# A change to a kernel

A Trainium2 kernel in raw Bass. Each change is traced through the code before it is run; then its result is given, and at the end why.

## The inputs

From the reference program:

~~~python
kernel_name = 'mk_adaln_attn_ffn_d1_seqx_r8_b8c92d'
~~~

The reference program's inputs, by name, type and shape:

~~~text
x: float32 [128, 32, 512]
cond_128: float32 [128, 128]
fside_S_0: float32 [32]
L0_cond_W0: float32 [128, 128]
L0_cond_b0: float32 [128]
L0_cond_W1: float32 [128, 128]
L0_cond_b1: float32 [128]
L0_cond_W2: float32 [128, 8]
L0_cond_b2: float32 [8]
L0_cond_weight: float32 [8, 32, 32, 1]
L0_cond_bias_k: float32 [8, 32]
L0_attn_in_proj_w: float32 [10304, 512]
L0_attn_conv_weight: float32 [6144, 4]
L0_attn_conv_bias: float32 [6144]
L0_attn_dt_bias: float32 [64]
L0_attn_A_log: float32 [64]
L0_attn_D: float32 [64]
L0_attn_norm_weight: float32 [4096]
L0_attn_out_proj_w: float32 [512, 4096]
L0_cond2_weight: float32 [32, 8, 9]
L0_cond2_c_weight: float32 [32, 128]
L0_ffn_qweight: int32 [8, 512, 16]
L0_ffn_lut4: float32 [512, 16]
L0_ffn_lut8: float32 [512, 256]
L0_ffn_bias: float32 [512]
~~~

## The kernel

This version passes the check below. Parts that the changes do not touch are left out, as marked.

~~~python
from contextlib import ExitStack
import concourse.bass as bass
from concourse import mybir
F32 = mybir.dt.float32
F32R = mybir.dt.float32r
BF16 = mybir.dt.bfloat16
I32 = mybir.dt.int32
ALU = mybir.AluOpType
ACT = mybir.ActivationFunctionType
AX = mybir.AxisListType
ds = bass.ds
P = 128
NB, L, DM = 128, 32, 512
TOK = NB * L
BLK = 512
NBLK = TOK // BLK
TT = BLK // P
BT = P // L
KC = DM // P
H, HP, NS, G = 64, 64, 128, 8
INNER = H * HP
GN = G * NS
CONV = INNER + 2 * GN
HG = H // G
GI = INNER // G
CT = GI // P
TAPS = 4
EPS = 1e-5
NEXP = 8
NCODE = 256
OT = DM // P
NIT = G * NBLK
CPI = NCODE // NIT
KW = 9
R = 4
NQ = (KW - 1 + R - 1) // R + 1
XW = DM + R * (NQ - 1)
CG = 8
NCBQ = KW * R
MASK_T2 = 64.0 * 64.0 * (1.0 + 2.0 ** -23)
DECAY_FLOOR = -200.0
LOGA_CAP = 85.0
PASSES = ((0, 0), (0, 1), (1, 0))
NCV = 2 + CT
NWC = NCV + CT + KC
C4 = 16 // NBLK
SEGB = TT * HG * L // 512
NSTAGE = 4
PREP = 8
PROJ_BANK = (0, 1, 2, 0, 1, 2, 0, 1, 2, 0)
class Shared:
    pass
def stage1(nc, a, sh):
    with ExitStack() as ctx:
        def sb(name, shape, dt=F32):
            return ctx.enter_context(nc.sbuf_tensor(name, shape, dt))
        def sem(name):
            return ctx.enter_context(nc.semaphore(name))
# ... lines 59 to 100 left out
        p_mlp = ctx.enter_context(nc.psum_tensor("p_mlp", [P, 512], F32))
        p_agg = [ctx.enter_context(nc.psum_tensor(f"p_agg{u}", [P, 512], F32)) for u in range(2)]
        p_wdt = ctx.enter_context(nc.psum_tensor("p_wdt", [P, 512], F32))
        p_h = [ctx.enter_context(nc.psum_tensor(f"p_h{u}", [P, 512], F32)) for u in range(2)] + p_agg
        p_dt = [ctx.enter_context(nc.psum_tensor(f"p_dt{u}", [P, 512], F32)) for u in range(2)]
# ... lines 106 to 129 left out
        with nc.Block() as block:
# ... lines 131 to 148 left out
                def load_x(j, u):
                    sp.dma_start(xb[u][:, :, :], x_blk[ds(j, 1)].rearrange("o p t d -> p (o t) d")).then_inc(s_x[u], 16)
# ... lines 151 to 179 left out
            def _(pool):
# ... lines 181 to 191 left out
                pool.iota(sh.code_no[:, :], pattern=[[1, NCODE]], base=0, channel_multiplier=0,
                          allow_small_or_imprecise_dtypes=True).then_inc(s_const, 1)
                pool.memset(sh.mask_cb[:, :], 1.0).then_inc(s_const, 1)
                pool.memset(sh.mask_gt[:, :], 1.0).then_inc(s_const, 1)
# ... lines 196 to 206 left out
                pool.memset(sh.neg_half[:, :], -0.5).then_inc(s_const, 1)
                pool.memset(sh.ones[:, :], 1.0).then_inc(s_const, 1)
                pool.memset(w4[:, :, :], 0.0).then_inc(s_const, 1)
                pool.memset(sh.w8[:, :, :], 0.0).then_inc(s_const, 1)
# ... lines 211 to 219 left out
            def _(pe):
# ... lines 221 to 227 left out
                pe.wait_ge(s_dve, 2)
                pe.matmul(p_mlp[:, 160:160 + L], cond_t[:, :], cw_t[:, :], start=True, stop=True).then_inc(s_pe, 1)
                pe.matmul(p_mlp[:, 256:256 + NB], w0[:, :], cond_t[:, :], start=True, stop=True).then_inc(s_pe, 1)
                pe.wait_ge(s_act, 2)
                pe.matmul(p_mlp[:, 384:384 + NB], w1[:, :], h1[:, :], start=True, stop=True).then_inc(s_pe, 1)
                pe.wait_ge(s_act, 3)
                pe.matmul(p_mlp[:, 192:192 + NEXP], h2[:, :], w2[:, :], start=True, stop=True).then_inc(s_pe, 1)
                pe.wait_ge(s_dve, 7)
                pe.transpose(p_agg[0][0:NEXP, 0:NB], att[:, :], sh.ident[:, :]).then_inc(s_pe, 1)
                pe.wait_ge(s_dve, 8)
                for u in range(2):
                    pe.matmul(p_agg[u][:, :], att_t[:, :], experts[:, u * 512:(u + 1) * 512], start=True, stop=True)
                pe.matmul(p_mlp[:, 208:208 + L], att_t[:, :], bias_k[:, :], start=True, stop=True).then_inc(s_pe, 1)
                pe.wait_ge(s_mix, 16 * (BT + 1))
                with pe.Fori(0, NBLK // 2) as jj:
                    def mix_chunk(u, k):
                        j = 2 * jj + u
                        pe.wait_ge(s_lo, KC * j + k + 1)
                        for t in range(TT):
                            pe.matmul(p_h[k][:, t * P:(t + 1) * P], xb[u][:, t, k * P:(k + 1) * P],
                                      mix[:, ds(TT * j + t, 1), :].rearrange("p o n -> p (o n)"),
                                      start=(t == 0), stop=False, skip_group_check=True)
                        pe.matmul(p_h[k][:, :], ones_row[:, :], aggb_row[:, ds(BLK * j, BLK)],
                                  start=False, stop=True, skip_group_check=True).then_inc(s_hp, 1)
                    def dt_block(u):
                        j = 2 * jj + u
                        pe.wait_ge(s_lo, KC * (j + 1) + KC)
                        pe.wait_ge(s_dtpos, j + 1)
                        for n, (l, r) in enumerate(PASSES):
                            for k in range(KC):
                                ins = pe.matmul(p_dt[u][0:H, :], wdt_t[:, l, k, :], ht[u][:, r, k, :],
                                                start=(n == 0 and k == 0), stop=(n == 2 and k == KC - 1))
                        ins.then_inc(s_dtp, 1)
# ... lines 261 to 292 left out
                    def high(u, k):
                        act.wait_ge(s_hp, KC * (2 * jj + u) + k + 1)
                        act.activation(ht[u][:, 0, k, :], p_h[k][:, :], ACT.Copy).then_inc(s_hi, 1)
                    def softplus_log(u):
                        j = 2 * jj + u
                        act.wait_ge(s_dtp, j + 1)
                        act.wait_ge(s_dtsp, j + 1)
                        act.activation(sp_e[:, :], p_dt[u][0:H, :], ACT.Abs, bias=dtb[:, :]).then_inc(s_dtabs, 1)
                        act.wait_ge(s_dtabs, j + 1)
                        act.activation(sp_e[:, :], sp_e[:, :], ACT.Exp, scale=-1.0).then_inc(s_dtexp, 1)
                        act.wait_ge(s_dtexp, 2 * j + 1)
                        act.activation(sp_e[:, :], sp_e[:, :], ACT.Ln, bias=1.0).then_inc(s_dtexp, 1)
# ... lines 305 to 313 left out
            def _(dve):
                plane = bits[:, :, :].rearrange("p (t n w) s -> p t n (w s)", t=OT, n=4)
                def take_bits(half, first, last):
                    for s in range(first, last):
                        ins = dve.tensor_scalar(bits[:, :, s].rearrange("p (t n) -> p t n", t=OT),
                                                qw[:, :, 4 * half:4 * half + 4, :].rearrange("p t n w -> p t (n w)"), s, 1,
                                                ALU.logical_shift_right, ALU.bitwise_and)
                    ins.then_inc(s_bits, 1)
# ... lines 322 to 335 left out
                dve.wait_ge(s_dve, 4)
                dve.tensor_reduce(nmax[:, :], logit[:, :], axis=AX.X, op=ALU.max, negate=True).then_inc(s_dve, 1)
                dve.wait_ge(s_act, 4)
                dve.reciprocal(erec[:, :], esum[:, :]).then_inc(s_dve, 1)
                dve.wait_ge(s_dve, 6)
                dve.tensor_scalar(att[:, :], att[:, :], erec[:, :], None, ALU.mult).then_inc(s_dve, 1)
                dve.wait_ge(s_pe, 7)
                dve.tensor_copy(att_t[:, :], p_agg[0][0:NEXP, 0:NB]).then_inc(s_dve, 1)
# ... lines 344 to 373 left out
                dve.wait_ge(s_neg, 3)
                dve.tensor_scalar(sh.neg_a[:, :], sh.neg_a[:, :], -1.0, None, ALU.mult).then_inc(s_neg, 1)
                dve.wait_ge(s_bits, n + 1)
                with dve.Fori(0, NBLK // 2) as jj:
                    picked = [0]
                    def pick4(count):
                        for _ in range(count):
                            n = picked[0]
                            picked[0] += 1
                            dve.wait_ge(s_w4, 2 * C4 * OT * jj + n + 1)
                            dve.tensor_scalar(pick[:, n % 2, :], code4[:, n % OT, :], sh.code_no[:, ds(2 * C4 * jj + n // OT, 1)],
                                              lut4[:, n % OT, ds(2 * C4 * jj + n // OT, 1)], ALU.is_equal, ALU.mult).then_inc(s_pick, 1)
                    def low(u, k):
                        dve.wait_ge(s_hi, KC * (2 * jj + u) + k + 1)
                        dve.tensor_tensor(ht[u][:, 1, k, :], p_h[k][:, :], ht[u][:, 0, k, :].bitcast(F32), ALU.subtract).then_inc(s_lo, 1)
                    def softplus(u):
                        j = 2 * jj + u
                        blk = dt_t[:, ds(BLK * j, BLK)]
                        dve.wait_ge(s_dtabs, j + 1)
                        dve.tensor_scalar(blk, p_dt[u][0:H, :], dtb[:, :], 0.0, ALU.add, ALU.max).then_inc(s_dtpos, 1)
                        pick4(1)
                        dve.wait_ge(s_dtexp, 2 * j + 2)
                        dve.wait_ge(s_dtpos, j + 3)
                        dve.tensor_tensor(blk, blk, sp_e[:, :], ALU.add).then_inc(s_dtsp, 1)
                    for u in range(2):
                        for k in range(KC):
                            if u and k == 2:
                                softplus(0)
                            low(u, k)
                            pick4(2 if k < 2 else 1)
                    softplus(1)
                    pick4(2 * C4 * OT - picked[0])
# ... lines 406 to 410 left out
def stage2(nc, a, sh):
    with ExitStack() as ctx:
        def sb(name, shape, dt=F32):
            return ctx.enter_context(nc.sbuf_tensor(name, shape, dt))
        def sem(name):
            return ctx.enter_context(nc.semaphore(name))
        stage = [sb(f"stage{n}", [P, DM]) for n in range(NSTAGE)]
        wt = sb("wt", [P, NCV + CT, 2, KC, P], F32R)
        wot = sb("wot", [P, 2, CT, DM], F32R)
        wnext = sb("wnext", [P, 2, 2, DM], F32R)
        cvw = sb("cvw", [P, NCV, TAPS])
        cvb = sb("cvb", [P, NCV])
        dsk = sb("dsk", [P, CT])
        nw = sb("nw", [P, CT])
        ht = sb("ht", [P, 2, KC, BLK], F32R)
        acc = sb("acc", [P, TT, DM])
        xc = sb("xc", [P, NCV, BLK])
        z = sb("z", [P, CT, BLK])
        y = sb("y", [P, CT, BLK])
        gy = sb("gy", [P, 2, CT, BLK], F32R)
        adt = sb("adt", [P, TT, HG])
        adts = sb("adts", [P, 2, TT * HG], F32R)
        segr = sb("segr", [P, 2, TT * HG, L], F32R)
        decay = y[:, CT // 2:, :].rearrange("p c n -> p (c n)").rearrange("p (t h l) -> p t h l", t=TT, h=HG)
        cbm = sb("cbm", [P, TT, P])
        dtx = sb("dtx", [P, TT, GI])
        m = sb("m", [P, TT, HG, P])
        rv = sb("rv", [P, TT])
        r = sb("r", [P, TT])
        pick = sb("pick8", [P, 2, DM])
        warm = sb("warm", [P, 1])
        bank = [ctx.enter_context(nc.psum_tensor(f"bank{n}", [P, 512], F32)) for n in range(8)]
        XT, SEG, CB, YB, OUT, SSQ, NEXT = (3, 4), (5, 7), 6, (6, 7), (2, 3, 4, 5), 6, (3, 4)
        s_stage = [sem(f"s2_stage{n}") for n in range(NSTAGE)]
        s_wps = sem("s2_wps")
        s_whi = sem("s2_whi")
        s_wlo = sem("s2_wlo")
        s_raw = [sem(f"s2_raw{u}") for u in range(2)]
        s_nps = sem("s2_nps")
        s_nhi = sem("s2_nhi")
        s_nlo = sem("s2_nlo")
        s_nst = sem("s2_nst")
        s_wt = [sem(f"s2_wt{n}") for n in range(NCV + CT)]
        s_wot = sem("s2_wot")
        s_cvp = sem("s2_conv_params")
# ... lines 456 to 462 left out
        s_conv = sem("s2_conv")
        s_silu = sem("s2_silu")
        s_z = sem("s2_z")
        s_adt = sem("s2_adt")
        s_segr = sem("s2_segr")
        s_seg = sem("s2_seg")
        s_exp = sem("s2_exp")
        s_xt = sem("s2_xt")
        s_dtx = sem("s2_dtx")
        s_cb = sem("s2_cb")
        s_cbm = sem("s2_cbm")
        s_m = sem("s2_m")
        s_yp = sem("s2_yp")
        s_y = sem("s2_y")
# ... lines 477 to 488 left out
        NCP, NDP = 6, 3
        NPJ = NCV + CT
        with nc.Block() as block:
            @block.sync
            def _(sp):
# ... lines 494 to 501 left out
                def load_h(j):
                    sp.dma_start(ht[:, :, :, :].rearrange("p a k n -> p (a k n)").bitcast(F32), sh.h_d[j]).then_inc(s_ht, 16)
                def load_conv_params(g):
                    for lo, n, c0 in ((0, 1, INNER + g * NS), (1, 1, INNER + GN + g * NS), (2, CT, g * GI)):
                        sp.dma_start(cvw[:, lo:lo + n, :], cw[ds(c0, n * P), :].rearrange("(c p) k -> p c k", p=P)).then_inc(s_cvp, 16)
                        sp.dma_start(cvb[:, lo:lo + n], cb[ds(c0, n * P), :].rearrange("(c p) o -> p (c o)", p=P)).then_inc(s_cvp, 16)
                def load_d_norm(g):
                    for u in range(2):
                        sp.dma_start(dsk[u * HP:(u + 1) * HP, :], d_v[u, ds(g, 1), :].to_broadcast([HP, CT])).then_inc(s_dnp, 16)
                    sp.dma_start(nw[:, :], nw_v[ds(g, 1)].rearrange("o p c -> p (o c)")).then_inc(s_dnp, 16)
                def rows_of(n, g):
                    if n >= NPJ:
                        return w_out[(n - NPJ) * P:(n - NPJ + 1) * P, ds(g * GI, GI)]
                    first = ([2 * INNER + g * NS, 2 * INNER + GN + g * NS] + [INNER + g * GI + c * P for c in range(CT)]
                             + [g * GI + c * P for c in range(CT)])
                    return w_in[ds(first[n], P), :]
                def next_chunks(j):
                    return 2 + j, (j % 2 if j < NBLK - KC else NPJ + j - (NBLK - KC))
                def load_raw(g, j):
                    for u, n in enumerate(next_chunks(j)):
                        sp.dma_start(stage[u][:, :], rows_of(n, g)).then_inc(s_raw[u], 16)
                def step(g, j, resid, last):
# ... lines 524 to 532 left out
                    if turn:
                        for n in range(NPJ - 1):
# ... lines 535 to 537 left out
                            if n == NCV:
                                sp.wait_ge(s_conv, NCV * (it + 1))
                                load_conv_params(nxt)
                    sp.wait_ge(s_nlo, 2 * it + 2)
# ... lines 542 to 579 left out
                for j in range(NBLK):
                    step(G - 1, j, acc_v, True)
                sp.wait_ge(s_accst, 16 * NIT + 16)
                sp.wait_ge(s_nst, 32 * NIT + 32)
            @block.gpsimd
            def _(pool):
                pool.sem_inc(s_segr, 2)
                pool.sem_inc(s_w8, 2)
                with pool.Fori(0, NIT) as it:
                    added = [0]
                    def add8(count=1):
                        for _ in range(count):
                            n = added[0]
                            added[0] += 1
                            pool.wait_ge(s_pick, CPI * OT * it + n + 1)
                            pool.wait_ge(s_w8, CPI * OT * it + n + 2)
                            pool.tensor_tensor(sh.w8[:, n % OT, :], sh.w8[:, n % OT, :], pick[:, n % 2, :], ALU.add).then_inc(s_w8, 1)
                    def low(c):
                        pool.wait_ge(s_uhi, CT * it + c + 1)
                        pool.tensor_tensor(gy[:, 1, c, :], z[:, c, :], gy[:, 0, c, :].bitcast(F32), ALU.subtract).then_inc(s_ulo, 1)
                    add8(4)
                    for half in range(2):
                        pool.wait_ge(s_adt, 4 * it + 3 + half)
                        pool.wait_ge(s_seg, SEGB * it + SEGB)
                        pool.tensor_tensor(segr[:, half, :, :], adts[:, half, :].bitcast(F32).unsqueeze(2).to_broadcast([P, TT * HG, L]),
                                           sh.mask_le[:, :].unsqueeze(1).to_broadcast([P, TT * HG, L]), ALU.mult).then_inc(s_segr, 1)
                    add8(4)
                    low(0)
                    low(1)
                    add8(2)
                    low(2)
                    low(3)
                    add8(2)
                    pool.wait_ge(s_rv, it + 2)
                    pool.tensor_tensor(r[:, :], rv[:, :], sh.neg_half[:, 0:TT], ALU.pow).then_inc(s_r, 1)
                    add8(CPI * OT - added[0])
            @block.tensor
            def _(pe):
                pe.sem_inc(s_seg, SEGB)
                for n in range(NWC):
                    slot = n % NSTAGE
# ... lines 621 to 623 left out
                    for k in range(KC):
                        ins = pe.transpose(bank[n % PREP][:, k * P:(k + 1) * P], stage[slot][:, k * P:(k + 1) * P], sh.ident[:, :])
                    ins.then_inc(s_wps, 1)
                pe.wait_ge(s_wlo, NWC)
                with pe.Fori(0, G) as g:
                    with pe.Fori(0, NBLK) as j:
                        it = NBLK * g + j
                        def project(n):
                            pe.wait_ge(s_wt[n], 16 * g + 16)
                            pb = bank[PROJ_BANK[n]]
                            for q, (l, rr) in enumerate(PASSES):
                                for k in range(KC):
                                    ins = pe.matmul(pb[:, :], wt[:, n, l, k, :], ht[:, rr, k, :],
                                                    start=(q == 0 and k == 0), stop=(q == 2 and k == KC - 1))
                            ins.then_inc(s_proj, 1)
                        def turn_x(t):
                            for c in range(CT):
                                ins = pe.transpose(bank[XT[t % 2]][:, c * P:(c + 1) * P], xc[:, 2 + c, t * P:(t + 1) * P], sh.ident[:, :])
                            ins.then_inc(s_xt, 1)
                        def scan(c):
                            for u in range(2):
                                for t in range(TT):
                                    if c == 0 and u == 0:
                                        pe.wait_ge(s_m, TT * it + t + 1)
                                    h = 2 * c + u
                                    ins = pe.matmul(bank[YB[c % 2]][u * HP:(u + 1) * HP, t * P:(t + 1) * P], dtx[:, t, h * HP:(h + 1) * HP],
                                                    m[:, t, h, :], start=True, stop=True)
                            ins.then_inc(s_yp, 1)
                        pe.wait_ge(s_ht, 16 * it + 16)
                        for n in range(NCV):
                            if n == 0:
                                pe.wait_ge(s_z, CT * it + CT)
                            elif n == 2:
                                pe.wait_ge(s_acc, TT * it + 1)
                            elif n >= 3:
                                pe.wait_ge(s_conv, NCV * it + n - 2)
                            project(n)
                        pe.wait_ge(s_segr, 2 * it + 4)
                        pe.wait_ge(s_acc, TT * it + TT)
                        pe.wait_ge(s_y, CT * it + CT)
                        for q in range(SEGB):
                            for half in range(2):
                                ins = pe.matmul(bank[SEG[q]][:, :], sh.mask_gtr[:, :],
                                                segr[:, half, q * 2 * HG:(q + 1) * 2 * HG, :].rearrange("p h l -> p (h l)"),
                                                start=(half == 0), stop=(half == 1))
                            ins.then_inc(s_seg, 1)
                        pe.wait_ge(s_conv, NCV * it + 4)
                        project(NCV)
                        pe.wait_ge(s_silu, NCV * it + 2)
                        pe.wait_ge(s_rv, it + 1)
                        for t in range(TT):
                            ins = pe.matmul(bank[CB][:, t * P:(t + 1) * P], xc[:, 0, t * P:(t + 1) * P], xc[:, 1, t * P:(t + 1) * P],
                                            start=True, stop=True)
                        ins.then_inc(s_cb, 1)
                        pe.wait_ge(s_silu, NCV * it + NCV)
                        for t in range(TT):
                            if t >= 2:
                                pe.wait_ge(s_dtx, TT * it + t - 1)
                            turn_x(t)
                        for c in (1, 2):
                            pe.wait_ge(s_conv, NCV * it + 4 + c)
                            project(NCV + c)
                        for u in range(2):
                            pe.wait_ge(s_raw[u], 16 * it + 16)
                            pe.wait_ge(s_dtx, TT * it + 3 + u)
                            for k in range(KC):
                                ins = pe.transpose(bank[NEXT[u]][:, k * P:(k + 1) * P], stage[u][:, k * P:(k + 1) * P], sh.ident[:, :])
                            ins.then_inc(s_nps, 1)
                        pe.wait_ge(s_cbm, it + 1)
                        scan(0)
                        pe.wait_ge(s_exp, SEGB * it + SEGB)
                        scan(1)
                        pe.wait_ge(s_z, CT * it + CT + 1)
                        project(NCV + 3)
                        for c in (2, 3):
                            pe.wait_ge(s_y, CT * it + CT + c - 1)
                            scan(c)
                        pe.wait_ge(s_z, CT * it + CT + 3)
                        pe.wait_ge(s_nlo, 2 * it + 2)
                        pe.wait_ge(s_wot, 16 * KC * g + 16 * KC)
                        for c in range(CT):
                            if c == CT - 2:
                                pe.wait_ge(s_y, CT * it + CT + 3)
                                pe.wait_ge(s_sqsum, (CT - 1) * (it + 1))
                                for t in range(TT):
                                    ins = pe.matmul(bank[SSQ][:, t * P:(t + 1) * P], y[:, 0, t * P:(t + 1) * P], sh.ones[:, :],
                                                    start=True, stop=True)
                                ins.then_inc(s_ssq, 1)
                            pe.wait_ge(s_ulo, CT * it + c + 1)
                            for t in range(TT):
                                for q, (l, rr) in enumerate(PASSES):
                                    ins = pe.matmul(bank[OUT[t]][:, :], gy[:, l, c, t * P:(t + 1) * P], wot[:, rr, c, :],
                                                    start=(c == 0 and q == 0), stop=(c == CT - 1 and q == 2))
                                if c == CT - 1:
                                    ins.then_inc(s_out, 1)
            @block.scalar
            def _(act):
                act.sem_inc(s_z, CT)
                for n in range(NWC):
                    act.wait_ge(s_wps, n + 1)
                    if n < NPJ:
                        act.activation(wt[:, n, 0, :, :].rearrange("p k c -> p (k c)"), bank[n % PREP][:, :], ACT.Copy).then_inc(s_whi, 1)
                    else:
                        k = n - NPJ
                        act.activation(wot[:, 0, :, k * P:(k + 1) * P], bank[n % PREP][:, :].rearrange("p (c d) -> p c d", c=CT),
                                       ACT.Copy).then_inc(s_whi, 1)
                with act.Fori(0, G) as g:
                    with act.Fori(0, NBLK) as j:
                        it = NBLK * g + j
                        def silu(n):
                            act.wait_ge(s_conv, NCV * it + n + 1)
                            act.activation(xc[:, n, :], xc[:, n, :], ACT.Silu).then_inc(s_silu, 1)
                        def gate(c):
                            act.wait_ge(s_proj, NPJ * it + NCV + c + 1)
                            act.activation(z[:, c, :], bank[PROJ_BANK[NCV + c]][:, :], ACT.Silu).then_inc(s_z, 1)
                        def high(c):
                            act.wait_ge(s_u, CT * it + c + 1)
                            act.activation(gy[:, 0, c, :], z[:, c, :], ACT.Copy).then_inc(s_uhi, 1)
                            act.activation(y[:, c, :], y[:, c, :], ACT.Square).then_inc(s_sq, 1)
                        act.activation(warm[:, :], sh.ones[:, 0:1], ACT.Silu)
                        for n in range(NCV):
                            act.wait_ge(s_proj, NPJ * it + n + 1)
                            if n == 0:
                                act.wait_ge(s_cvp, 16 * NCP * g + 16 * NCP)
                            act.activation(xc[:, n, :], bank[PROJ_BANK[n]][:, :], ACT.Identity, bias=cvb[:, n:n + 1],
                                           scale=cvw[:, n, TAPS - 1:TAPS]).then_inc(s_tap, 1)
                            if n:
                                silu(n - 1)
                        silu(NCV - 1)
                        gate(0)
                        for q in range(SEGB):
                            act.wait_ge(s_seg, SEGB * it + SEGB + q + 1)
                            act.activation(decay[:, 2 * q:2 * q + 2, :, :].rearrange("p t h l -> p (t h l)"),
                                           bank[SEG[q]][:, :], ACT.Exp).then_inc(s_exp, 1)
                        gate(1)
                        gate(2)
                        for u in range(2):
                            act.wait_ge(s_nps, 2 * it + u + 1)
                            act.wait_ge(s_nst, 32 * it + 32)
                            act.activation(wnext[:, u, 0, :], bank[NEXT[u]][:, :], ACT.Copy).then_inc(s_nhi, 1)
                        high(0)
                        high(1)
                        gate(3)
                        high(2)
                        high(3)
            @block.vector
            def _(dve):
# ... lines 771 to 773 left out
                for n in range(NWC):
                    dve.wait_ge(s_whi, n + 1)
                    if n < NPJ:
                        dve.tensor_tensor(wt[:, n, 1, :, :].rearrange("p k c -> p (k c)"), bank[n % PREP][:, :],
                                          wt[:, n, 0, :, :].rearrange("p k c -> p (k c)").bitcast(F32), ALU.subtract).then_inc(s_wlo, 1)
                    else:
                        k = n - NPJ
                        dve.tensor_tensor(wot[:, 1, :, k * P:(k + 1) * P], bank[n % PREP][:, :].rearrange("p (c d) -> p c d", c=CT),
                                          wot[:, 0, :, k * P:(k + 1) * P].bitcast(F32), ALU.subtract).then_inc(s_wlo, 1)
                with dve.Fori(0, G) as g:
                    with dve.Fori(0, NBLK) as j:
                        it = NBLK * g + j
                        picked = [0]
                        def pick8(count=1):
                            for _ in range(count):
                                n = picked[0]
                                picked[0] += 1
                                dve.wait_ge(s_w8, CPI * OT * it + n + 1)
                                dve.tensor_scalar(pick[:, n % 2, :], sh.code8[:, n % OT, :], sh.code_no[:, ds(CPI * it + n // OT, 1)],
                                                  sh.lut8[:, n % OT, ds(CPI * it + n // OT, 1)], ALU.is_equal, ALU.mult).then_inc(s_pick, 1)
                        dve.wait_ge(s_segr, 2 * it + 2)
                        dve.tensor_tensor(adt[:, :, :], sh.dt[:, ds(TT * j, TT), ds(HG * g, HG)],
                                          sh.neg_a[:, ds(HG * g, HG)].unsqueeze(1).to_broadcast([P, TT, HG]), ALU.mult).then_inc(s_adt, 1)
                        dve.wait_ge(s_adt, 4 * it + 1)
                        dve.tensor_scalar(adt[:, :, :], adt[:, :, :], DECAY_FLOOR, None, ALU.max).then_inc(s_adt, 1)
# ... lines 799 to 802 left out
                        dve.tensor_tensor(adts[:, 1, :], adt_v, adts[:, 0, :].bitcast(F32), ALU.subtract).then_inc(s_adt, 1)
                        pick8(2)
                        for n in range(NCV):
                            dve.wait_ge(s_tap, NCV * it + n + 1)
                            for k in range(1, TAPS):
                                src = bank[PROJ_BANK[n]][:, :].rearrange("p (b l) -> p b l", l=L)[:, :, 0:L - k]
                                dst = xc[:, n, :].rearrange("p (b l) -> p b l", l=L)[:, :, k:L]
                                ins = dve.scalar_tensor_tensor(dst, src, cvw[:, n, TAPS - 1 - k:TAPS - k], dst, ALU.mult, ALU.add)
                                if k < TAPS - 1:
                                    ins.then_inc(s_cvstep, 1)
                                    dve.wait_ge(s_cvstep, (TAPS - 2) * (NCV * it + n) + k)
                            ins.then_inc(s_conv, 1)
                            if n < 4:
                                pick8()
                        pick8(2)
                        dve.wait_ge(s_cb, it + 1)
                        dve.tensor_tensor(cbm[:, :, :], bank[CB][:, :].rearrange("p (t n) -> p t n", t=TT),
                                          sh.mask_cb[:, :].unsqueeze(1).to_broadcast([P, TT, P]), ALU.mult).then_inc(s_cbm, 1)
                        for t in range(TT):
                            dve.wait_ge(s_xt, TT * it + t + 1)
                            dve.tensor_tensor(dtx[:, t, :].rearrange("p (h c) -> p h c", h=HG),
                                              bank[XT[t % 2]][:, :].rearrange("p (h c) -> p h c", h=HG),
                                              sh.dt[:, ds(TT * j + t, 1), ds(HG * g, HG)].rearrange("p o h -> p (o h)").unsqueeze(2).to_broadcast([P, HG, HP]),
                                              ALU.mult).then_inc(s_dtx, 1)
                        dve.wait_ge(s_cbm, it + 1)
                        for t in range(TT):
                            dve.wait_ge(s_exp, SEGB * it + t // 2 + 1)
                            dve.tensor_tensor(m[:, t, :, :].rearrange("p h (c l) -> p h c l", l=L),
                                              cbm[:, t, :].rearrange("p (c l) -> p c l", l=L).unsqueeze(1).to_broadcast([P, HG, BT, L]),
                                              decay[:, t, :, :].unsqueeze(2).to_broadcast([P, HG, BT, L]), ALU.mult).then_inc(s_m, 1)
                        for u in range(2):
                            dve.wait_ge(s_nhi, 2 * it + u + 1)
                            dve.tensor_tensor(wnext[:, u, 1, :], bank[NEXT[u]][:, :], wnext[:, u, 0, :].bitcast(F32),
                                              ALU.subtract).then_inc(s_nlo, 1)
                        for c in range(CT):
                            dve.wait_ge(s_yp, CT * it + c + 1)
                            if c == 0:
                                dve.wait_ge(s_dnp, 16 * NDP * g + 16 * NDP)
                            dve.scalar_tensor_tensor(y[:, c, :], xc[:, 2 + c, :], dsk[:, c:c + 1], bank[YB[c % 2]][:, :],
                                                     ALU.mult, ALU.add).then_inc(s_y, 1)
                            dve.wait_ge(s_z, CT * it + CT + c + 1)
                            dve.wait_ge(s_y, CT * it + CT + c + 1)
                            dve.scalar_tensor_tensor(z[:, c, :], z[:, c, :], nw[:, c:c + 1], y[:, c, :], ALU.mult, ALU.mult).then_inc(s_u, 1)
                            if c == 1:
                                pick8(2)
                        for c in range(1, CT):
                            dve.wait_ge(s_sq, CT * it + c + 1)
                            if c > 1:
                                dve.wait_ge(s_sqsum, (CT - 1) * it + c - 1)
                            dve.tensor_tensor(y[:, 0, :], y[:, 0, :], y[:, c, :], ALU.add).then_inc(s_sqsum, 1)
                        pick8(2)
                        dve.wait_ge(s_ssq, it + 1)
                        dve.tensor_scalar(rv[:, :], bank[SSQ][:, :].rearrange("p (t n) -> p t n", t=TT)[:, :, 0], 1.0 / GI, EPS,
                                          ALU.mult, ALU.add).then_inc(s_rv, 1)
                        pick8(2)
                        dve.wait_ge(s_r, it + 1)
                        dve.wait_ge(s_accin, 16 * it + 16)
                        for t in range(TT):
                            dve.wait_ge(s_out, TT * it + t + 1)
                            dve.scalar_tensor_tensor(acc[:, t, :], bank[OUT[t]][:, :], r[:, t:t + 1], acc[:, t, :],
                                                     ALU.mult, ALU.add).then_inc(s_acc, 1)
                        pick8(CPI * OT - picked[0])
def stage3(nc, a, sh, out):
    with ExitStack() as ctx:
        def sb(name, shape, dt=F32):
            return ctx.enter_context(nc.sbuf_tensor(name, shape, dt))
        def sem(name):
            return ctx.enter_context(nc.semaphore(name))
# ... lines 871 to 881 left out
        sq = [sb(f"sq{u}", [P, R, P]) for u in range(2)]
        sqs = [sb(f"sqs{u}", [P, P]) for u in range(2)]
        hot = sb("hot", [P, TT])
        cold = sb("cold", [P, TT])
        x3t = sb("x3t", [P, 2, TT, R, P], F32R)
        res = sb("res", [P, TT, DM])
        p_cv = [ctx.enter_context(nc.psum_tensor(f"p_cv{u}", [P, 512], F32)) for u in range(2)]
        p_ss = [ctx.enter_context(nc.psum_tensor(f"p_ss{u}", [P, 512], F32)) for u in range(2)]
        p_y = [[ctx.enter_context(nc.psum_tensor(f"p_y{u}{q}", [P, 512], F32)) for q in range(2)] for u in range(2)]
# ... lines 891 to 907 left out
        s_ss = sem("s3_ss")
# ... lines 909 to 915 left out
        with nc.Block() as block:
# ... lines 917 to 921 left out
                def load_rows(j):
                    sp.dma_start(x2[:, :, :], x2_v[ds(j, 1)].rearrange("o p t d -> p (o t) d")).then_inc(s_x2, 16)
                def load_shifted(j, u):
                    for s in range(R):
                        sp.dma_start(x2s[u][s * L:(s + 1) * L, :, R - s:R - s + DM],
                                     x2s_v[ds(j, 1)].rearrange("o i b d -> i (o b) d")).then_inc(s_x2s[u], 16)
                def store(j):
                    sp.wait_ge(s_fin, TT * (j + 1) + 2)
                    sp.dma_start(out_v[ds(j, 1)].rearrange("o p t d -> p (o t) d"), res[:, :, :]).then_inc(s_out, 16)
# ... lines 931 to 970 left out
                    def low(t):
                        pool.wait_ge(s_x3hi, TT * j + t + 1)
                        pool.tensor_tensor(x3t[:, 1, t, :, :].rearrange("p r n -> p (r n)"), x3[t % 2][:, :, :].rearrange("p r n -> p (r n)"),
                                           x3t[:, 0, t, :, :].rearrange("p r n -> p (r n)").bitcast(F32), ALU.subtract).then_inc(s_x3lo, 1)
                    def with_bias(t):
                        pool.wait_ge(s_fin, TT * j + 2)
                        pool.tensor_tensor(xb[:, t, :], x2[:, t, :], bias[:, :], ALU.add).then_inc(s_xb, 1)
# ... lines 978 to 985 left out
            def _(pe):
# ... lines 987 to 1001 left out
                with pe.Fori(0, NBLK // 2) as jj:
                    for u in range(2):
                        j = 2 * jj + u
                        def conv(t):
                            pe.wait_ge(s_x3, TT * j + t + 1)
                            for b in range(BT):
                                for q in range(NQ):
                                    ins = pe.matmul(p_cv[t % 2][:, b * P:(b + 1) * P],
                                                    x2s[u][:, BT * t + b, R * q:R * q + DM].rearrange("p (m r) -> p r m", r=R)[:, 0, :],
                                                    cbq[:, q, :, :].rearrange("p r o -> p (r o)"),
                                                    start=(q == 0), stop=(q == NQ - 1))
                            ins.then_inc(s_cv, 1)
                        def squares(t):
                            pe.wait_ge(s_sqs, TT * j + t + 3)
                            pe.wait_ge(s_hot, 2 * (TT * j + t) + 2)
                            pe.matmul(p_ss[t % 2][:, 0:P], sqs[t % 2][:, :], sh.ones[:, :], start=True, stop=True).then_inc(s_ss, 1)
                        def ffn(t):
                            pe.wait_ge(s_x3lo, TT * j + t + 3)
                            pe.wait_ge(s_fin, TT * j + t + 1)
                            for q in range(2):
                                for n, (l, rr) in enumerate(PASSES):
                                    for r in range(R):
                                        ins = pe.matmul(p_y[t % 2][q][:, :], x3t[:, l, t, r, :], wq[:, q, rr, r, :],
                                                        start=(n == 0 and r == 0), stop=(n == 2 and r == R - 1))
                            ins.then_inc(s_y, 1)
# ... lines 1027 to 1055 left out
            def _(dve):
# ... lines 1057 to 1063 left out
                for s in range(R):
                    rows = slice(s * L, (s + 1) * L)
                    same = gmask[rows, rows].rearrange("p (g o) -> p g o", o=CG)
                    for q in range(NQ):
                        for r in range(R):
                            k = R * q + s - r
                            if 0 <= k < KW:
                                dve.tensor_tensor(cbq[rows, q, r, :].rearrange("p (g o) -> p g o", o=CG),
                                                  cbn[rows, :, k].unsqueeze(1).to_broadcast([L, L // CG, CG]), same,
                                                  ALU.mult).then_inc(s_cbq, 1)
                n = 0
                for q in (1, 0):
# ... lines 1076 to 1080 left out
                with dve.Fori(0, NBLK) as j:
                    def context(t):
                        dve.wait_ge(s_cv, TT * j + t + 1)
                        dve.wait_ge(s_x3lo, TT * j + t + 1)
                        dve.tensor_tensor(x3[t % 2][:, :, :].rearrange("p r (b o) -> p r b o", o=L),
                                          p_cv[t % 2][:, :].rearrange("p (b r o) -> p r b o", r=R, o=L),
                                          ctxb[:, ds((TT * j + t) * P, P)].rearrange("p (b o) -> p b o", o=L).unsqueeze(1).to_broadcast([P, R, BT, L]),
                                          ALU.add).then_inc(s_x3, 1)
                    def norm(t):
                        dve.wait_ge(s_sq, TT * j + t + 1)
                        dve.wait_ge(s_hot, 2 * (TT * j + t) + 2)
                        dve.tensor_reduce(sqs[t % 2][:, :], sq[t % 2][:, :, :].rearrange("p r n -> p n r"), axis=AX.X, op=ALU.add).then_inc(s_sqs, 1)
                    def choose(t):
                        dve.wait_ge(s_ss, TT * j + t + 1)
                        dve.tensor_scalar(hot[:, t:t + 1], p_ss[t % 2][:, 0:1], MASK_T2, None, ALU.is_gt).then_inc(s_hot, 1)
                        dve.tensor_scalar(cold[:, t:t + 1], p_ss[t % 2][:, 0:1], MASK_T2, None, ALU.is_le).then_inc(s_hot, 1)
                    def finish(t):
                        dve.wait_ge(s_y, TT * j + t + 1 + TT)
                        dve.wait_ge(s_xb, TT * j + t + 1)
                        dve.wait_ge(s_hot, 2 * (TT * j + t + 1) + 4)
                        if t == 0:
                            dve.wait_ge(s_out, 16 * j + 16)
                        dve.scalar_tensor_tensor(res[:, t, :], p_y[t % 2][1][:, :], hot[:, t:t + 1], xb[:, t, :],
                                                 ALU.mult, ALU.add).then_inc(s_half, 1)
                        dve.wait_ge(s_half, TT * j + t + 1)
                        dve.scalar_tensor_tensor(res[:, t, :], p_y[t % 2][0][:, :], cold[:, t:t + 1], res[:, t, :],
                                                 ALU.mult, ALU.add).then_inc(s_fin, 1)
                    context(0)
                    norm(0)
# ... lines 1110 to 1123 left out
def build(nc, a, out):
    sh = Shared()
    with ExitStack() as ctx:
        def sb(name, shape, dt=F32):
            return ctx.enter_context(nc.sbuf_tensor(name, shape, dt))
        ctx.enter_context(nc.allow_non_contiguous_dma(reason="parameters laid out by channel, a few KB"))
        sh.ident = sb("ident", [P, P])
        sh.mask_cb = sb("mask_cb", [P, P])
        sh.mask_gt = sb("mask_gt", [P, P])
        sh.mask_gtr = sb("mask_gtr", [P, P], F32R)
        sh.mask_le = sb("mask_le", [P, L])
        sh.neg_half = sb("neg_half", [P, TT])
        sh.ones = sb("ones", [P, P])
        sh.code_no = sb("code_no", [P, NCODE])
        sh.dt = sb("dt_all", [P, TOK // P, H])
        sh.neg_a = sb("neg_a", [P, H])
        sh.code8 = sb("code8", [P, OT, DM], BF16)
        sh.lut8 = sb("lut8", [P, OT, NCODE])
        sh.w8 = sb("w8", [P, OT, DM])
        sh.h_d = nc.dram_tensor("h_d", (NBLK, P, 2 * KC * BLK), F32).ap()
        sh.acc_d = nc.dram_tensor("acc_d", (TOK, DM), F32).ap()
        sh.agg_d = nc.dram_tensor("agg_d", (NB, L, L), F32).ap()
        sh.aggb_d = nc.dram_tensor("aggb_d", (NB, L), F32).ap()
        sh.ctxb_d = nc.dram_tensor("ctxb_d", (NB, L), F32).ap()
        sh.wt_d = nc.dram_tensor("wt_d", (G, NWC, P, 2 * KC * P), F32).ap()
        sh.w4_d = nc.dram_tensor("w4_d", (P, OT * DM), F32).ap()
# ... lines 1150 to 1152 left out
_INS = ["x", "cond_128", "fside_S_0", "L0_cond_W0", "L0_cond_b0", "L0_cond_W1", "L0_cond_b1", "L0_cond_W2", "L0_cond_b2",
# ... lines 1154 to 1156 left out
def kernel(**inputs):
# ... lines 1158 to 1162 left out
    for name in _INS:
        v = np.ascontiguousarray(inputs[name])
        arrays[f"in_{name}"] = v
        aps[name] = nc.dram_tensor(f"in_{name}", v.shape, mybir.dt.from_np(v.dtype), kind="ExternalInput").ap()
    out = nc.dram_tensor("out_0", (NB, L, DM), F32, kind="ExternalOutput").ap()
# ... lines 1168 to 1171 left out
~~~

## The check

Each version is built for the chip and then run in the instruction-level simulator with its race detector on. The run must end, and the outputs must be finite and agree with the reference within bounds. A version can fail by a data race, a semaphore race, a deadlock, NaN or inf, wrong values, a read of memory that it has not written, or a refusal by the build. The simulator fills memory that was never written with NaN and refuses most reads of bytes that still belong to an earlier tile. The race detector takes semaphore waits and drains, with what follows from them, as order. Queue order serves between TensorE's matmuls and transposes, except in the row-tile case below; on another engine it does not order a compute instruction's write after an earlier compute instruction's read, whatever the distance. It also counts as data races, when nothing orders them, two engines on one PSUM bank and 32-partition quadrant, reads included; two matmuls from different row tiles of one tiling mode into one bank and quadrant; and two Pool instructions in which different Q7 cores both read or both write the same 16 partitions, the cores being counted from each operand's start partition. A wait on an engine's compute instruction covers its earlier compute instructions. Most reads of SBUF or PSUM bytes last written under another tensor's name are refused, padding included.

## Change 1, to the kernel above

~~~diff
--- before.py
+++ after.py
@@ -36,6 +36,7 @@
 NQ = (KW - 1 + R - 1) // R + 1
 XW = DM + R * (NQ - 1)
 CG = 8
+NSQ = 32
 NCBQ = KW * R
 MASK_T2 = 64.0 * 64.0 * (1.0 + 2.0 ** -23)
 DECAY_FLOOR = -200.0
@@ -440,7 +441,7 @@
         pick = sb("pick8", [P, 2, DM])
         warm = sb("warm", [P, 1])
         bank = [ctx.enter_context(nc.psum_tensor(f"bank{n}", [P, 512], F32)) for n in range(8)]
-        XT, SEG, CB, YB, OUT, SSQ, NEXT = (3, 4), (5, 7), 6, (6, 7), (2, 3, 4, 5), 6, (3, 4)
+        XT, SEG, CB, YB, OUT, SSQ, NEXT = (3, 4), (5, 7), 6, (6, 7), (2, 3, 4, 5), 6, (5, 1)
         s_stage = [sem(f"s2_stage{n}") for n in range(NSTAGE)]
         s_wps = sem("s2_wps")
         s_whi = sem("s2_whi")
@@ -603,10 +604,10 @@
                         pool.wait_ge(s_seg, SEGB * it + SEGB)
                         pool.tensor_tensor(segr[:, half, :, :], adts[:, half, :].bitcast(F32).unsqueeze(2).to_broadcast([P, TT * HG, L]),
                                            sh.mask_le[:, :].unsqueeze(1).to_broadcast([P, TT * HG, L]), ALU.mult).then_inc(s_segr, 1)
-                    add8(4)
+                    add8(2)
                     low(0)
                     low(1)
-                    add8(2)
+                    add8(3)
                     low(2)
                     low(3)
                     add8(2)
@@ -675,17 +676,21 @@
                             ins = pe.matmul(bank[CB][:, t * P:(t + 1) * P], xc[:, 0, t * P:(t + 1) * P], xc[:, 1, t * P:(t + 1) * P],
                                             start=True, stop=True)
                         ins.then_inc(s_cb, 1)
-                        pe.wait_ge(s_silu, NCV * it + NCV)
-                        for t in range(TT):
-                            if t >= 2:
-                                pe.wait_ge(s_dtx, TT * it + t - 1)
-                            turn_x(t)
                         for c in (1, 2):
                             pe.wait_ge(s_conv, NCV * it + 4 + c)
                             project(NCV + c)
+                            for t in (2 * c - 2, 2 * c - 1):
+                                if c == 1:
+                                    pe.wait_ge(s_silu, NCV * it + NCV)
+                                else:
+                                    pe.wait_ge(s_dtx, TT * it + t - 1)
+                                turn_x(t)
                         for u in range(2):
                             pe.wait_ge(s_raw[u], 16 * it + 16)
-                            pe.wait_ge(s_dtx, TT * it + 3 + u)
+                            if u == 0:
+                                pe.wait_ge(s_exp, SEGB * it + 1)
+                            else:
+                                pe.wait_ge(s_z, CT * it + CT + 2)
                             for k in range(KC):
                                 ins = pe.transpose(bank[NEXT[u]][:, k * P:(k + 1) * P], stage[u][:, k * P:(k + 1) * P], sh.ident[:, :])
                             ins.then_inc(s_nps, 1)
@@ -700,13 +705,14 @@
                             scan(c)
                         pe.wait_ge(s_z, CT * it + CT + 3)
                         pe.wait_ge(s_nlo, 2 * it + 2)
+                        pe.wait_ge(s_dtx, TT * it + TT)
                         pe.wait_ge(s_wot, 16 * KC * g + 16 * KC)
                         for c in range(CT):
                             if c == CT - 2:
                                 pe.wait_ge(s_y, CT * it + CT + 3)
                                 pe.wait_ge(s_sqsum, (CT - 1) * (it + 1))
                                 for t in range(TT):
-                                    ins = pe.matmul(bank[SSQ][:, t * P:(t + 1) * P], y[:, 0, t * P:(t + 1) * P], sh.ones[:, :],
+                                    ins = pe.matmul(bank[SSQ][:, t * NSQ:(t + 1) * NSQ], y[:, 0, t * P:(t + 1) * P], sh.ones[:, 0:NSQ],
                                                     start=True, stop=True)
                                 ins.then_inc(s_ssq, 1)
                             pe.wait_ge(s_ulo, CT * it + c + 1)
@@ -747,14 +753,15 @@
                                 act.wait_ge(s_cvp, 16 * NCP * g + 16 * NCP)
                             act.activation(xc[:, n, :], bank[PROJ_BANK[n]][:, :], ACT.Identity, bias=cvb[:, n:n + 1],
                                            scale=cvw[:, n, TAPS - 1:TAPS]).then_inc(s_tap, 1)
-                            if n:
+                            if 0 < n < NCV - 1:
                                 silu(n - 1)
-                        silu(NCV - 1)
-                        gate(0)
                         for q in range(SEGB):
                             act.wait_ge(s_seg, SEGB * it + SEGB + q + 1)
                             act.activation(decay[:, 2 * q:2 * q + 2, :, :].rearrange("p t h l -> p (t h l)"),
                                            bank[SEG[q]][:, :], ACT.Exp).then_inc(s_exp, 1)
+                        silu(NCV - 2)
+                        silu(NCV - 1)
+                        gate(0)
                         gate(1)
                         gate(2)
                         for u in range(2):
@@ -814,22 +821,29 @@
                             ins.then_inc(s_conv, 1)
                             if n < 4:
                                 pick8()
-                        pick8(2)
                         dve.wait_ge(s_cb, it + 1)
                         dve.tensor_tensor(cbm[:, :, :], bank[CB][:, :].rearrange("p (t n) -> p t n", t=TT),
                                           sh.mask_cb[:, :].unsqueeze(1).to_broadcast([P, TT, P]), ALU.mult).then_inc(s_cbm, 1)
-                        for t in range(TT):
+                        def scan_matrix(t):
+                            dve.wait_ge(s_exp, SEGB * it + t // 2 + 1)
+                            dve.tensor_tensor(m[:, t, :, :].rearrange("p h (c l) -> p h c l", l=L),
+                                              cbm[:, t, :].rearrange("p (c l) -> p c l", l=L).unsqueeze(1).to_broadcast([P, HG, BT, L]),
+                                              decay[:, t, :, :].unsqueeze(2).to_broadcast([P, HG, BT, L]), ALU.mult).then_inc(s_m, 1)
+                        def times_dt(t):
                             dve.wait_ge(s_xt, TT * it + t + 1)
                             dve.tensor_tensor(dtx[:, t, :].rearrange("p (h c) -> p h c", h=HG),
                                               bank[XT[t % 2]][:, :].rearrange("p (h c) -> p h c", h=HG),
                                               sh.dt[:, ds(TT * j + t, 1), ds(HG * g, HG)].rearrange("p o h -> p (o h)").unsqueeze(2).to_broadcast([P, HG, HP]),
                                               ALU.mult).then_inc(s_dtx, 1)
                         dve.wait_ge(s_cbm, it + 1)
-                        for t in range(TT):
-                            dve.wait_ge(s_exp, SEGB * it + t // 2 + 1)
-                            dve.tensor_tensor(m[:, t, :, :].rearrange("p h (c l) -> p h c l", l=L),
-                                              cbm[:, t, :].rearrange("p (c l) -> p c l", l=L).unsqueeze(1).to_broadcast([P, HG, BT, L]),
-                                              decay[:, t, :, :].unsqueeze(2).to_broadcast([P, HG, BT, L]), ALU.mult).then_inc(s_m, 1)
+                        scan_matrix(0)
+                        scan_matrix(1)
+                        times_dt(0)
+                        times_dt(1)
+                        scan_matrix(2)
+                        scan_matrix(3)
+                        times_dt(2)
+                        times_dt(3)
                         for u in range(2):
                             dve.wait_ge(s_nhi, 2 * it + u + 1)
                             dve.tensor_tensor(wnext[:, u, 1, :], bank[NEXT[u]][:, :], wnext[:, u, 0, :].bitcast(F32),
@@ -844,7 +858,7 @@
                             dve.wait_ge(s_y, CT * it + CT + c + 1)
                             dve.scalar_tensor_tensor(z[:, c, :], z[:, c, :], nw[:, c:c + 1], y[:, c, :], ALU.mult, ALU.mult).then_inc(s_u, 1)
                             if c == 1:
-                                pick8(2)
+                                pick8(3)
                         for c in range(1, CT):
                             dve.wait_ge(s_sq, CT * it + c + 1)
                             if c > 1:
@@ -852,7 +866,7 @@
                             dve.tensor_tensor(y[:, 0, :], y[:, 0, :], y[:, c, :], ALU.add).then_inc(s_sqsum, 1)
                         pick8(2)
                         dve.wait_ge(s_ssq, it + 1)
-                        dve.tensor_scalar(rv[:, :], bank[SSQ][:, :].rearrange("p (t n) -> p t n", t=TT)[:, :, 0], 1.0 / GI, EPS,
+                        dve.tensor_scalar(rv[:, :], bank[SSQ][:, 0:TT * NSQ].rearrange("p (t n) -> p t n", t=TT)[:, :, 0], 1.0 / GI, EPS,
                                           ALU.mult, ALU.add).then_inc(s_rv, 1)
                         pick8(2)
                         dve.wait_ge(s_r, it + 1)
@@ -1014,7 +1028,7 @@
                         def squares(t):
                             pe.wait_ge(s_sqs, TT * j + t + 3)
                             pe.wait_ge(s_hot, 2 * (TT * j + t) + 2)
-                            pe.matmul(p_ss[t % 2][:, 0:P], sqs[t % 2][:, :], sh.ones[:, :], start=True, stop=True).then_inc(s_ss, 1)
+                            pe.matmul(p_ss[t % 2][:, 0:NSQ], sqs[t % 2][:, :], sh.ones[:, 0:NSQ], start=True, stop=True).then_inc(s_ss, 1)
                         def ffn(t):
                             pe.wait_ge(s_x3lo, TT * j + t + 3)
                             pe.wait_ge(s_fin, TT * j + t + 1)
~~~

### Trace

1. The hunks, in order.
 - A constant `NSQ = 32`.
 - `NEXT` moves from banks (3, 4) to (5, 1).
 - Pool `add8` counts around `low` go from 4, 2 to 2, 3.
 - PE: `turn_x` interleaved with `project(NCV + 1)` and `project(NCV + 2)`; the NEXT guards change from `s_dtx` 3+u to `s_exp`/`s_z`.
 - PE: new `s_dtx` wait before OUT; SSQ narrowed to 32 columns per t in bank 6.
 - ACT: both Exps now precede `silu(4)`, `silu(5)`, `gate(0)`.
 - DVE: `pick8(2)` dropped, the `m` and `dtx` writes interleaved, `pick8(3)` at c == 1, `rv` reads stride 32.
 - stage3: `p_ss` narrowed to 32 columns.

2. Constants: TT=4, CT=4, NCV=6, SEGB=2, KC=4, NPJ=10, CPI*OT=16. PROJ_BANK gives bank 0 to projects 0, 3, 6, 9; bank 1 to 1, 4, 7; bank 2 to 2, 5, 8.

3. NEXT[0] in bank 5. Its earlier user in the iteration is SEG[0], read by Exp q=0. DVE counts `s_exp` as SEGB*it + t//2 + 1, so Exp q=0 of trip `it` gives SEGB*it+1, exactly the new PE wait. The next writer is OUT[3] (bank 5), behind `pe.wait_ge(s_nlo, 2 * it + 2)`, which needs both DVE subtracts. Closed.

4. NEXT[1] in bank 1. The earlier user is project(7), read by gate(1). `act.sem_inc(s_z, CT)` starts the count at 4, so gate(1) brings CT*it+CT+2, the value waited for. The next writer is project(1) of the next trip, after the same `s_nlo` wait. Closed.

5. OUT banks 3 and 4 were formerly protected through NEXT. Now the last readers are `times_dt(2)` and `times_dt(3)`; the new `pe.wait_ge(s_dtx, TT * it + TT)` ahead of OUT covers them. `turn_x(2)` into bank 3 waits `s_dtx` TT*it+1 and `turn_x(3)` into bank 4 waits TT*it+2, matching `times_dt(0)` and `times_dt(1)`. Closed for the banks.

6. Exp moved earlier on ACT: can it block? Exp waits for `s_seg`, from PE after `s_segr`, `s_acc`, `s_y` and conv waits up to NCV*it+3 (project(5)). Those convs need taps 0..2 only, and ACT issues all six taps before the Exps. `silu(4)`, `silu(5)` follow; PE needs all six silus only at `turn_x(0)`, after SEG, project(6), CB and project(7). CB needs `s_silu` 2, already issued in the tap loop. No cycle. `decay` aliases y[:, 2:]; the previous trip's reads of y precede PE's `s_acc` TT*it+TT wait, which precedes SEG and so Exp.

7. Pick and add counts. Pick n needs `s_w8` 16it+n+1 with 2 as the starting value, so n-1 adds. Picks 0..5 come in the conv part: pick 5 needs 4 adds, given by the first `add8(4)`. Pool then adds 4 and 5, and waits in `low(0)`, `low(1)`. At c == 1, DVE issues picks 6, 7, 8: pick 7 needs 6 adds (present); pick 8 needs 7 adds, so add 6, which follows `low(1)`, needing `s_uhi` 2, needing `s_u` 2, which was incremented just before. No cycle. Adds 6, 7, 8 then let picks 9 and 10 through (8 and 9 adds). Adds 9 and 10 follow `low(3)`, and picks 11 and 12 need 10 and 11 adds, present. The last 3 picks meet the last 5 adds after `s_r`. Totals are 16 and 16.

8. SSQ: matmul out is 32 columns at t*32, moving operand `sh.ones[:, 0:NSQ]`, written by `pool.memset(sh.ones...)`. `rv` reads `[:, 0:128]` viewed as t=4, n=32, column 0. The values are unchanged, every read byte written by the matmul. `p_ss[:, 0:32]` is read only at `[:, 0:1]` in `choose`. Both legal and consistent.

9. Now the reads of `dtx` and `m` in `scan`. The matmul reads `dtx[:, t, h*HP:...]` and `m[:, t, h, :]`. Its wait is `pe.wait_ge(s_m, TT * it + t + 1)`, only at c == 0 and u == 0. In the old DVE order all four `dtx` writes stood before the first `m` write, so any `s_m` wait also covered `dtx`. The new order is: scan_matrix(0), scan_matrix(1), times_dt(0), times_dt(1), scan_matrix(2), scan_matrix(3), times_dt(2), times_dt(3). Is `dtx` still covered for each t?

10. At it=0, t=0 and t=1: `turn_x(2)` waited `s_dtx` ≥ 1 and `turn_x(3)` waited `s_dtx` ≥ 2, earlier on PE. Covered.

11. At t=2: the wait is `s_m` ≥ 3, met when scan_matrix(2) completes. The writer of `dtx[:, 2]` is times_dt(2), issued after scan_matrix(3), giving `s_dtx` = 3. At t=3 the wait is `s_m` ≥ 4, met by scan_matrix(3), still before times_dt(2) and times_dt(3).

12. Could another PE wait cover `s_dtx` 3 and 4? Between `turn_x(3)` and `scan(0)` the waits are `s_raw[u]`, `s_exp` SEGB*it+1, `s_z` CT*it+CT+2 and `s_cbm` it+1. `s_raw` follows DMA loads for this trip, not this trip's times_dt. `s_exp` and `s_z` come from ACT: Exp, silus and gates, none of which waits for `s_dtx` or anything DVE issues after scan_matrix. `s_cbm` is an earlier DVE instruction. The removed line `pe.wait_ge(s_dtx, TT * it + 3 + u)` was the one that gave 3 and 4. The added `s_dtx` TT*it+TT wait stands after `scan(3)`, too late.

13. Therefore PE's read of `dtx[:, 2, 0:64]` in `scan(0)` has no order with DVE's write in times_dt(2), and likewise t=3. A wait on `s_m` covers earlier DVE instructions, not later ones. The same gap recurs in every trip; in later trips the stale bytes would be the previous trip's `dtx`. On trip 0 the bytes could be unwritten, but the unordered pair exists on every schedule.

14. Remaining places: project(7) waits conv 5 (bank 1, conv 4) and project(8) waits conv 6 (bank 2, conv 5). Scan into bank 6 follows `s_cbm`; scan(1) into bank 7 follows `s_exp` SEGB*it+2. These hold. The initial increments of `s_y`, `s_acc` and `s_rv` fall in left-out lines, and the change leaves them alone.

15. Weighing: banks, semaphore counts and pick/add handshakes hold. The certain fault is the `dtx[:, 2]` and `dtx[:, 3]` reads in `scan(0)`, not ordered with their DVE writers. An unwritten read on the first trip is possible but depends on timing. The forecast is that the race detector reports PE against DVE on `dtx`.

Verdict before the run: it fails with a data race (chance of passing: 4 in 100).

### Result

The version failed with a data race.

~~~text
RaceCondition: Single-core race (core 0)
WRITE(dtx) without proper synchronization with prior op READ(dtx) which is PE instruction #501, but this WRITE is only synchronized with PE instructions through #486.
Prior Instruction I-2125 :  PE Matmult wait:S[s2_m]>=R[PE_tmp_2122] out=[dt.float32@bank6_set+256:[[512, 64], [1, 128]]] in=[dt.float32@m_set+2048:[[4096, 128], [1, 128]], dt.float32@dtx_set+1024:[[2048, 128], [1, 64]]] start_tensor_calc=True stop_tensor_calc=True tile_size=(128, 64) tile_position=(0, 0) 
Current Instruction I-2679 : DVE TensorTensor out=[dt.float32@dtx_set+1024:[[2048, 128], [1, 512]]] in=[dt.float32@bank3_set:[[512, 128], [1, 512]], dt.float32@dt_all_set:R[DVE_tmp_2688][[2048, 128], [1, 8], [0, 64]]] op=AluOpType.mult  update:S[s2_dtx]++1
~~~

## Trying a fix

Steps 9 to 13 found this fault. Both `dtx_set+1024` operands are `dtx[:, 2]`: PE I-2125 reads it beside `m_set+2048`, which is t = 2, and DVE I-2679 writes it from `bank3_set` in `times_dt(2)`. The `s_m` wait no longer covers that write, so `scan(0)` needs its own `s_dtx` wait.

~~~diff
--- before.py
+++ after.py
@@ -647,4 +647,5 @@
                                     if c == 0 and u == 0:
                                         pe.wait_ge(s_m, TT * it + t + 1)
+                                        pe.wait_ge(s_dtx, TT * it + t + 1)
                                     h = 2 * c + u
                                     ins = pe.matmul(bank[YB[c % 2]][u * HP:(u + 1) * HP, t * P:(t + 1) * P], dtx[:, t, h * HP:(h + 1) * HP],
~~~

Each `times_dt(t)` raises `s_dtx` to TT * it + t + 1, so the first read of every `dtx[:, t]` now follows its write, and later scans follow on PE. All four `turn_x` calls stand before `scan(0)`, and DVE needs nothing from the scans until `s_yp`, so no cycle arises. Bank reuse and pick counts recount correctly; the main risk is a second fault in left-out lines. Chance of passing: 93 in 100.

The patched version passed the check.

The pass confirms that the added wait closes the reported race and that no second fault shows; the patched version was not run on a chip. It cures the fault and gives up only the overlap that the fault allowed. One wait for TT * it + TT ahead of `scan(0)` would also order the reads. No run tested a hunk alone.

## Why change 1 failed

A wait on a compute instruction's count covers that engine's earlier compute instructions, as the check states, and none of its later ones. Before the change, all four `dtx` writes preceded the first `m` write on DVE, and the two `s_dtx` waits ahead of NEXT gave the last two counts as well. The Trainium skill's architecture page says that engines synchronize only through semaphores, so a chip could read old `dtx` too.

The trace in hindsight. Steps 9 to 13 decided it, and they hold. Step 12's remark on `s_raw` leans on the partly omitted `step`, and step 14 leaves the initial increments of `s_y`, `s_acc` and `s_rv` to unseen lines, as it says. The failing run settles the t = 2 pair. It does not name t = 3 or the trip, and whether NaN would appear was not shown. The patched version's pass fits the closings in steps 3 to 8 for the simulator. No second fault was named.

To carry over. When two producers' loops on one engine are interleaved, check every consumer that waited on only the later producer's semaphore. Check also what a removed wait was ordering beyond the PSUM bank it guarded.
